# A change to a kernel

A Trainium2 kernel in Tile for eight cores. Each change is traced through the code before it is run; then its result is given, and at the end why.

## The inputs

From the reference program:

~~~python
kernel_name = 'mk_seq_postln_d1_jaxref_r8_1ad984'
~~~

The reference program's inputs, by name, type and shape, before any split over the cores:

~~~text
L0_attn_x: bfloat16 [8, 512, 256]
L0_attn_Wq: bfloat16 [256, 256]
L0_attn_Wk: bfloat16 [64, 256]
L0_attn_Wv: bfloat16 [64, 256]
L0_attn_Wo: bfloat16 [256, 256]
L0_ffn_w_gate: bfloat16 [256, 1024]
L0_ffn_w_up: bfloat16 [256, 1024]
L0_ffn_w_down: bfloat16 [1024, 256]
~~~

## The kernel

This version passes the check below.

~~~python
import numpy as np
import ml_dtypes
import concourse.bass as bass
import concourse.tile as tile
from concourse import mybir
BF = mybir.dt.bfloat16
F32 = mybir.dt.float32
A = mybir.AluOpType
F = mybir.ActivationFunctionType
SCALE = 8.0 ** -0.5
EPS = 1e-5
S_MAX = 76.0
NQM = 3
S, D, H, G = 512, 256, 32, 8
SETS = [(0, 0), (0, 1), (0, 2), (1, 0), (1, 1), (1, 2), (2, 0), (2, 1)]
DUM = (10, 4, 24, 4, 0, 0, 10)
BLOCKS = [(0, 128), (128, 128), (256, 128), (384, 64), (448, 64)]
def input_shard_spec():
    return {"L0_attn_x": (("core_a", "core_b", "hbm"), None, None)}
def _consts():
    ident = np.eye(128, dtype=np.float32)
    pq = np.zeros((128, 256), np.float32)
    for i in range(3):
        for r in range(4):
            for d in range(8):
                rho, col = 32 * i + 8 * r + d, 32 * r + 8 * i + d
                pq[rho, col] = 1.0
                e, sgn = (d - 4, 1.0) if d >= 4 else (d + 4, -1.0)
                pq[32 * i + 8 * r + e, 128 + col] = sgn
    pkv = np.zeros((128, 192), np.float32)
    for g in range(G):
        for d in range(8):
            c = 8 * g + d
            pkv[c, c] = 1.0
            e, sgn = (d - 4, 1.0) if d >= 4 else (d + 4, -1.0)
            pkv[8 * g + e, 64 + c] = sgn
            pkv[64 + c, 128 + c] = 1.0
    sel = np.zeros((128, 8, 128), np.float32)
    ones = np.zeros((128, 24), np.float32)
    par_of = (np.arange(128) // 32) % 2
    ones[:, 16] = par_of == 0
    ones[:, 17] = par_of == 1
    for s, (t, i) in enumerate(SETS):
        for r in range(4):
            for d in range(8):
                sel[8 * s + d, s, 32 * r + 8 * i + d] = 1.0
                sel[64 + 8 * s + d, s, 32 * r + 8 * i + d] = 1.0
            ones[32 * r + 24 + i, 2 * s + r % 2] = 1.0
            ones[32 * r + 27 + i, 2 * s + r % 2] = 1.0
    ksel = np.zeros((128, 8), np.float32)
    for c in range(128):
        ksel[c, c % 64 // 8] = 1.0 / (8.0 * S_MAX ** 2)
    blk = np.kron(np.eye(16), np.ones((8, 8))).astype(np.float32)
    inv = 1.0 / 10000.0 ** (np.arange(0, 8, 2, dtype=np.float32) / 8)
    fr = np.einsum("i,j->ij", np.arange(S, dtype=np.float32), inv.astype(np.float32))
    emb = np.concatenate([fr, fr], -1)
    cos = np.tile(np.cos(emb).T, (16, 1))
    sin = np.tile(np.sin(emb).T, (16, 1))
    kcs = np.concatenate([cos[:64], sin[64:]], 0)
    return ident, pq, pkv, ones, cos, sin, kcs, sel, ksel, blk
def kernel(tc, ins, outs):
    nc = tc.nc
    out = outs[0]
    x = ins["L0_attn_x"]
    ident, pq, pkv, ones, cos, sin, kcs, sel, ksel, blk = _consts()
    bf = ml_dtypes.bfloat16
    cat = lambda *ps: np.ascontiguousarray(np.concatenate(ps, 1))
    c_a = nc.inline_tensor(cat(ident, pkv, ksel).astype(bf), name="c_a")
    c_b = nc.inline_tensor(cat(kcs).astype(bf), name="c_b")
    c_c = nc.inline_tensor(cat(pq, cos[:, :128], sin[:, :128], sel[:, 0, :], blk).astype(bf), name="c_c")
    c_d = nc.inline_tensor(cat(cos[:, 128:], sin[:, 128:]).astype(bf), name="c_d")
    c_e = nc.inline_tensor(cat(sel[:, 1:].reshape(128, 896)).astype(bf), name="c_e")
    c_f = nc.inline_tensor(np.ascontiguousarray(ones), name="c_f")
    import contextlib
    with contextlib.ExitStack() as es:
        cp = es.enter_context(tc.tile_pool(name="const", bufs=1))
        wp = es.enter_context(tc.tile_pool(name="work", bufs=2))
        pp = es.enter_context(tc.tile_pool(name="probs", bufs=4))
        psS = es.enter_context(tc.tile_pool(name="psS", bufs=2, space=bass.MemoryType.PSUM))
        psM = es.enter_context(tc.tile_pool(name="psM", bufs=4, space=bass.MemoryType.PSUM))
        ms = contextlib.ExitStack()
        ms.enter_context(tc.manual_schedule(engines={mybir.EngineType.PE, mybir.EngineType.Activation, mybir.EngineType.DVE, mybir.EngineType.Pool}))
        ca = cp.tile([128, 328], BF, name="ca")
        kcst = cp.tile([128, S], BF, name="kcst")
        cc_ = cp.tile([128, 768], BF, name="cc_")
        trig = cp.tile([128, 2, 384], BF, name="trig")
        ce = cp.tile([128, 896], BF, name="ce")
        selt = ce[:, 0:896].rearrange("p (a s) -> p a s", a=7)
        onesf = cp.tile([128, 24], F32, name="onesf")
        xs = cp.tile([128, 4, D], BF, name="xs")
        wq = cp.tile([96, 3, D], BF, name="wq")
        wkv = cp.tile([128, D], BF, name="wkv")
        wo = cp.tile([128, 2, D], BF, name="wo")
        wg = cp.tile([128, 2, 1024], BF, name="wg")
        wu = cp.tile([128, 2, 1024], BF, name="wu")
        wd = cp.tile([128, 2, 4, D], BF, name="wd")
        xv = x[0, :, :].rearrange("(t p) d -> p t d", p=128)
        nc.scalar.dma_start(out=ca[:], in_=c_a[:, :])
        nc.sync.dma_start(out=wkv[:64, :], in_=ins["L0_attn_Wk"][:, :])
        nc.sync.dma_start(out=wkv[64:, :], in_=ins["L0_attn_Wv"][:, :])
        nc.scalar.dma_start(out=xs[:, 0:2, :], in_=xv[:, 0:2, :])
        nc.sync.dma_start(out=xs[:, 2:4, :], in_=xv[:, 2:4, :])
        nc.scalar.dma_start(out=kcst[:], in_=c_b[:, :])
        nc.sync.dma_start(out=wq[:, 0:2, :], in_=ins["L0_attn_Wq"][0:192, :].rearrange("(t p) d -> p t d", p=96))
        nc.sync.dma_start(out=cc_[:], in_=c_c[:, :])
        nc.sync.dma_start(out=onesf[:], in_=c_f[:, :])
        nc.sync.dma_start(out=wq[:64, 2, :], in_=ins["L0_attn_Wq"][192:256, :])
        nc.sync.dma_start(out=ce[:], in_=c_e[:, :])
        nc.sync.dma_start(out=trig[:], in_=c_d[:, :].rearrange("p (a s) -> p a s", a=2))
        nc.sync.dma_start(out=wo[:], in_=ins["L0_attn_Wo"][:, :].rearrange("(t p) d -> p t d", p=128))
        nc.sync.dma_start(out=wg[:], in_=ins["L0_ffn_w_gate"][:, :].rearrange("(t p) i -> p t i", p=128))
        nc.sync.dma_start(out=wu[:], in_=ins["L0_ffn_w_up"][:, :].rearrange("(t p) i -> p t i", p=128))
        nc.sync.dma_start(out=wd[:], in_=ins["L0_ffn_w_down"][:, :].rearrange("(h j r) n -> j h r n", h=2, r=4))
        idt = ca[:, 0:128]
        pkvt = ca[:, 128:320]
        pqt = cc_[:, 0:256]
        trig0 = cc_[:, 256:512].rearrange("p (a s) -> p a s", a=2)
        sel0 = cc_[:, 512:640]
        blkt = cc_[:, 640:768]
        kselt = ca[:, 320:328]
        zero = cp.tile([128, 512], BF, name="zero")
        nc.vector.memset(zero[:], 0.0)
        mhalf = cp.tile([128, 1], F32, name="mhalf")
        nc.gpsimd.memset(mhalf[:], -0.5)
        id2 = cp.tile([128, 128], BF, name="id2")
        nc.gpsimd.tensor_scalar(id2[:], idt, 2.0, None, op0=A.mult)
        xT = cp.tile([128, 2, S], BF, name="xT")
        wqT = cp.tile([128, 3, 2, 256], BF, name="wqT")
        wkvT = cp.tile([128, 2, 192], BF, name="wkvT")
        woT = cp.tile([128, 2, D], BF, name="woT")
        woP = cp.tile([128, 2, D], BF, name="woP")
        wop = cp.tile([128, 2, 2, 128], BF, name="wop")
        QT = cp.tile([128, 3, S], BF, name="QT")
        KR = cp.tile([128, S], BF, name="KR")
        KF = cp.tile([128, 8, S], BF, name="KF")
        KPa = cp.tile([128, 9, 2, S], BF, name="KPa")
        KP = [[KPa[:, i, j, :] for j in range(2)] for i in range(8)]
        V = cp.tile([128, 4, G + 1, 9], BF, name="V")
        nc.gpsimd.memset(V[:, :, 0:G, 8:9], 1.0)
        sqk = cp.tile([128, S], BF, name="sqk")
        km = cp.tile([128, 1], BF, name="km")
        kr = cp.tile([128, 1], F32, name="kr")
        cl = cp.tile([128, 1], F32, name="cl")
        qm = cp.tile([128, NQM], F32, name="qm")
        fl = cp.tile([128, NQM], BF, name="fl")
        sqa = cp.tile([128, 128], BF, name="sqa")
        QG = cp.tile([128, 3, 128], BF, name="QG")
        QG1 = cp.tile([128, 128], BF, name="QG1")
        fli = cp.tile([1, 1], mybir.dt.int32, name="fli")
        onesb = cp.tile([128, 1], BF, name="onesb")
        nc.gpsimd.memset(onesb[:], 1.0)
        tiny = cp.tile([128, 1], BF, name="tiny")
        nc.gpsimd.memset(tiny[:], 1e-20)
        work = [0.0]
        def mm(o_, l_, r_, start, stop):
            nc.tensor.matmul(o_, l_, r_, start=start, stop=stop)
            n = 1
            for k in r_.shape[1:]:
                n *= k
            work[0] += n * l_.shape[0] / 128.0
        def tr(o_, i_, id_):
            nc.tensor.transpose(o_, i_, id_)
            work[0] += i_.shape[1] * i_.shape[0] / 128.0
        def warm(dst, n):
            if n <= 0:
                return
            nc.tensor.matmul(dst, zero[:, 0:128], zero[:, 0:n], start=True, stop=True)
            work[0] += n
        du = psM.tile([128, 512], F32, name="du", tag="om")
        for _ in range(6):
            warm(du[:], 512)
        pkw = psM.tile([128, 2, 192], F32, name="pkw", tag="om")
        for kt in range(2):
            mm(pkw[:, kt, :], wkv[:, kt * 128:(kt + 1) * 128], pkvt, True, True)
        nc.vector.tensor_copy(wkvT[:], pkw[:])
        pt = [psM.tile([128, 2, 256], BF, name="ptx", tag="om") for _ in range(2)]
        for hf in range(2):
            for tt in range(2):
                for kt in range(2):
                    tr(pt[hf][:, kt, tt * 128:(tt + 1) * 128], xs[:, 2 * hf + tt, kt * 128:(kt + 1) * 128], idt)
        nc.vector.tensor_copy(xT[:, :, 0:256], pt[0][:])
        nc.scalar.copy(xT[:, :, 256:512], pt[1][:])
        scA = psS.tile([128, 1024], F32, name="sc", tag="sc")
        scB = psS.tile([128, 1024], F32, name="sc", tag="sc")
        def wq_t(t, dst):
            n = 96 if t < 2 else 64
            for kt in range(2):
                mm(dst[:, kt * 256:(kt + 1) * 256], wq[:n, t, kt * 128:(kt + 1) * 128], pqt[:n, :], True, True)
        def q_mm(t, c0, cn, da, dr):
            for o_, lo in ((da, 0), (dr, 128)):
                for kt in range(2):
                    mm(o_, wqT[:, t, kt, lo:lo + 128], xT[:, kt, c0:c0 + cn], kt == 0, kt == 1)
        def q_rope(dst, pa, pr, shape, cos_, sin_, between=lambda: None):
            ta = wp.tile([128, 384], BF, name="ta")
            tb = wp.tile([128, 384], BF, name="tb")
            n = 1
            for k in shape:
                n *= k
            va, vb = ta[:, 0:n], tb[:, 0:n]
            if len(shape) == 2:
                va, vb = (v.rearrange("p (t q) -> p t q", t=shape[0]) for v in (va, vb))
            nc.vector.tensor_tensor(va, pa, cos_, op=A.mult)
            nc.vector.tensor_tensor(vb, pr, sin_, op=A.mult)
            between()
            nc.vector.tensor_tensor(dst, va, vb, op=A.add)
        pka = psM.tile([128, 512], F32, name="pka", tag="om")
        for hf in range(2):
            for kt in range(2):
                mm(pka[:, hf * 256:(hf + 1) * 256], wkvT[:, kt, 0:128], xT[:, kt, hf * 256:(hf + 1) * 256], kt == 0, kt == 1)
        for hf in range(2):
            cs = slice(hf * 256, (hf + 1) * 256)
            nc.vector.tensor_tensor(KR[:, cs], pka[:, cs], kcst[:, cs], op=A.mult)
        for hf in range(2):
            cs = slice(hf * 256, (hf + 1) * 256)
            nc.vector.tensor_tensor(sqk[:, cs], KR[:, cs], KR[:, cs], op=A.mult)
        wq_t(0, scA[:, 0:512])
        nc.scalar.copy(wqT[:, 0].rearrange("p k c -> p (k c)"), scA[:, 0:512])
        w1 = psM.tile([128, 512], F32, name="w1", tag="om")
        w2 = psM.tile([128, 512], F32, name="w2", tag="om")
        wq_t(1, w1[:])
        nc.scalar.copy(wqT[:, 1].rearrange("p k c -> p (k c)"), w1[:])
        pk = psM.tile([128, 512], F32, name="pk", tag="om")
        kmp = psM.tile([128, 512], F32, name="kmp", tag="om")
        mm(pk[:], sel0, KR[:], True, True)
        q_mm(0, 0, 128, scB[:, 0:128], scB[:, 128:256])
        mm(kmp[:, 127:128], idt, tiny[:], True, True)
        for kt in range(4):
            mm(kmp[:, 8 * kt:8 * kt + 8], sqk[:, kt * 128:(kt + 1) * 128], kselt, True, True)
        nc.vector.tensor_reduce(km[:], kmp[:, 0:32], axis=mybir.AxisListType.X, op=A.max)
        wq_t(2, w2[:])
        mm(kmp[:, 128:256], km[:, 0:1].to_broadcast([128, 128]), idt, True, True)
        nc.scalar.activation(sqa[:], scB[:, 0:128], F.Square)
        nc.scalar.activation(KP[0][0], pk[:], F.Identity, scale=onesf[:, 16:17], bias=onesf[:, 0:1])
        nc.scalar.activation(KP[0][1], pk[:], F.Identity, scale=onesf[:, 17:18], bias=onesf[:, 1:2])
        mm(kmp[:, 256:384], blkt, sqa[:], True, True)
        q_rope(QT[:, 0, 0:128], scB[:, 0:128], scB[:, 128:256], (128,), trig0[:, 0, :], trig0[:, 1, :],
               lambda: nc.vector.tensor_reduce(kr[:], kmp[:, 127:256], axis=mybir.AxisListType.X, op=A.max))
        nc.vector.reciprocal(cl[:], kr[:])
        def gate(dst, n2, src):
            nc.vector.scalar_tensor_tensor(dst, n2, cl[:], src, op0=A.is_le, op1=A.mult)
        def qmax(k, n2):
            nc.vector.tensor_reduce(qm[:, k:k + 1], n2, axis=mybir.AxisListType.X, op=A.max)
        gate(QG[:, 0, :], kmp[:, 256:384], QT[:, 0, 0:128])
        nc.vector.tensor_copy(wqT[:, 2].rearrange("p k c -> p (k c)"), w2[:])
        qmax(0, kmp[:, 256:384])
        for _ in range(3):
            warm(scA[:, 512:1024], 512)
        sqs = [cp.tile([128, 384], BF, name="sqs%d" % t) for t in range(3)]
        def n2_tile():
            return psM.tile([128, 384], F32, name="n2", tag="om")
        def norms_b():
            n2 = n2_tile()
            qv = QT[:, 1:3, 0:128]
            nc.vector.tensor_tensor(sqs[2][:, 0:256].rearrange("p (t q) -> p t q", t=2), qv, qv, op=A.mult)
            yield
            mm(n2[:, 0:256], blkt, sqs[2][:, 0:256], True, True)
            gate(QG[:, 1:3, :], n2[:, 0:256].rearrange("p (t q) -> p t q", t=2), qv)
            qmax(1, n2[:, 0:256])
        def square(t):
            nc.vector.tensor_tensor(sqs[t][:], QT[:, t, 128:512], QT[:, t, 128:512], op=A.mult)
        def norm_first():
            yield
            n2 = n2_tile()
            mm(n2[:, 0:128], blkt, sqs[0][:, 0:128], True, True)
            gate(QG1[:], n2[:, 0:128], QT[:, 0, 128:256])
            square(1)
            nc.gpsimd.tensor_tensor(sqs[1][:], sqs[1][:], sqs[0][:], op=A.add)
        def norm_last():
            yield
            n2 = n2_tile()
            mm(n2[:], blkt, sqs[1][:], True, False)
            mm(n2[:], blkt, sqs[2][:], False, True)
            qmax(2, n2[:])
            nc.vector.tensor_scalar(fl[:], qm[:], cl[:], None, op0=A.is_gt)
            mids.append(any_flag())
        def any_flag():
            yield
            ct = psM.tile([1, NQM], F32, name="ct", tag="om")
            mm(ct[:], onesb[:], fl[:], True, True)
            nc.vector.tensor_reduce(fli[:], ct[:], axis=mybir.AxisListType.X, op=A.max)
        def start(g):
            next(g)
            mids.append(g)
        def setup_rest():
            def kp_set(s, tag, engs):
                pk = psM.tile([128, 512], F32, name="pk", tag="om")
                mm(pk[:], selt[:, s - 1, :], KR[:], True, True)
                nc.vector.tensor_copy(KF[:, s, :], pk[:])
                for par in range(2):
                    engs[par].tensor_scalar(KP[s][par], KF[:, s, :], onesf[:, 16 + par:17 + par], onesf[:, 2 * s + par:2 * s + par + 1], op0=A.mult, op1=A.add)
            kp_set(1, "u", (nc.vector, nc.gpsimd))
            pv = psM.tile([128, 4, 64], F32, name="pv", tag="om")
            for kt in range(4):
                for k2 in range(2):
                    mm(pv[:, kt, :], xT[:, k2, kt * 128:(kt + 1) * 128], wkvT[:, k2, 128:192], k2 == 0, k2 == 1)
            nc.vector.tensor_copy(V[:, :, 0:G, 0:8], pv[:].rearrange("p k (g d) -> p k g d", g=G))
            yield
            kp_set(2, "om", (nc.gpsimd, nc.gpsimd))
            yield
            pa = psM.tile([128, 4, 128], F32, name="pa", tag="om")
            for t in (1, 2):
                q_mm(t, 0, 128, pa[:, t - 1, :], pa[:, t + 1, :])
            q_rope(QT[:, 1:3, 0:128], pa[:, 0:2, :], pa[:, 2:4, :], (2, 128), *(trig0[:, k:k + 1, :].to_broadcast([128, 2, 128]) for k in range(2)))
            nb = norms_b()
            next(nb)
            yield
            kp_set(3, "om", (nc.gpsimd, nc.gpsimd))
            yield
            tag = ["g", "u"]
            next(nb, None)
            for step in (4, "q0", 5, 6, "q1", 7, "q2"):
                if isinstance(step, int):
                    kp_set(step, "om", (nc.vector if step == 6 else nc.gpsimd, nc.gpsimd))
                    if step == 6:
                        square(0)
                    elif step == 7:
                        start(norm_first())
                else:
                    t = int(step[1])
                    pa = psM.tile([128, 384], F32, name="pa", tag="om")
                    pr = psM.tile([128, 384], F32, name="pr", tag="om")
                    for o_, lo in ((pa, 0), (pr, 128)):
                        for kt in range(2):
                            mm(o_[:], wqT[:, t, kt, lo:lo + 128], xT[:, kt, 128:512], kt == 0, kt == 1)
                        if lo == 0:
                            yield
                    q_rope(QT[:, t, 128:512], pa[:], pr[:], (384,), trig[:, 0, :], trig[:, 1, :])
                    if t == 2:
                        square(2)
                        mids.append(norm_last())
                yield
            pt = psM.tile([128, 2, D], BF, name="pto", tag="om")
            for kt in range(2):
                for ot in range(2):
                    tr(pt[:, kt, ot * 128:(ot + 1) * 128], wo[:, ot, kt * 128:(kt + 1) * 128], idt)
            nc.vector.tensor_copy(woT[:], pt[:])
            for ot in range(2):
                nc.gpsimd.tensor_copy(wop[:, ot].rearrange("p r (j d) -> p r j d", d=8), wo[:, ot, :].rearrange("p (j r d) -> p r j d", r=2, d=8))
            for _ in range(8):
                yield
            pt = psM.tile([128, 2, D], BF, name="ptp", tag="om")
            for par in range(2):
                for ot in range(2):
                    tr(pt[:, par, ot * 128:(ot + 1) * 128], wop[:, ot, par, :], idt)
            nc.vector.tensor_copy(woP[:], pt[:])
        def qsrc(chunk, t, p, b0, bn):
            if chunk < 16:
                return QG[p:p + 64, t, :]
            if chunk <= GATE + 1:
                return QG1[p:p + 64, :]
            return QT[p:p + 64, t, b0:b0 + bn]
        def scores(chunk, pad):
            bi, b0, bn, heads, last = chunks[chunk]
            sc = psS.tile([128, 1024], F32, name="sc", tag="sc")
            if pad > 0:
                warm(sc[:, 0:pad], pad)
            fill_scores(sc, heads, lambda t, p: qsrc(chunk, t, p, b0, bn))
            return sc
        def fill_scores(sc, heads, q_of):
            scv = sc[:].rearrange("p (b k q) -> p b k q", b=2, k=4)
            s, r = divmod(heads[0], 4)
            if len(heads) == 4:
                for kt in range(4):
                    for par in range(2):
                        for b in range(2):
                            p = 64 * b
                            mm(scv[:, b, kt, 64 * par:64 * par + 64], KP[s][par][p:p + 64, kt * 128:(kt + 1) * 128], q_of(SETS[s][0], p), True, True)
                return
            for kt in range(4):
                for b in range(2):
                    p = 64 * b
                    mm(scv[:, b, kt, :], KP[s][r][p:p + 64, kt * 128:(kt + 1) * 128], q_of(SETS[s][0], p), True, True)
        def exp(sc):
            pr = pp.tile([128, 1024], BF, name="pr")
            nc.scalar.activation(pr[:], sc[:], F.Exp, scale=SCALE)
            return pr[:].rearrange("p (b k n) -> p b k n", b=2, k=4)
        def av(o, pr, heads, bn):
            for b in range(2):
                h = heads[0] + 2 * b
                for kt in range(4):
                    mm(o[:, h if bn == 128 else h // 2, :], pr[:, b, kt, :], V[:, kt, h // 4, :], kt == 0, kt == 3)
        def ln_stats(y, n, eps, between=lambda: None):
            st = wp.tile([128, 6], F32, name="st")
            mv = wp.tile([128, 2], F32, name="mv")
            ve = wp.tile([128, 1], F32, name="ve")
            rs = wp.tile([128, 1], F32, name="rs")
            nc.vector.bn_stats(st[:n, :], y)
            between()
            nc.vector.bn_aggr(mv[:n, :], st[:n, :])
            between()
            nc.vector.tensor_scalar(ve[:n, :], mv[:n, 1:2], eps, None, op0=A.add)
            nc.gpsimd.tensor_tensor(rs[:n, :], ve[:n, :], mhalf[:n, :], op=A.pow)
            return mv, rs
        def ln_apply(dst, y, n, mr):
            nc.vector.tensor_scalar(dst, y, mr[0][:n, 0:1], mr[1][:n, :], op0=A.subtract, op1=A.mult)
        def act_apply(dst, y, n, mr):
            nm = wp.tile([128, 1], F32, name="nm")
            nc.gpsimd.tensor_scalar(nm[:n, :], mr[0][:n, 0:1], mr[1][:n, :], -1.0, op0=A.mult, op1=A.mult)
            nc.scalar.activation(dst, y, F.Identity, scale=mr[1][:n, :], bias=nm[:n, :])
        ffn_done = [0]
        tail = [False]
        fill = [lambda: None]
        def post(bi, o):
            b0 = BLOCKS[bi][0]
            def gap(n=1):
                for _ in range(n):
                    yield
            rd = wp.tile([128, H], F32, name="rd")
            on = wp.tile([128, 256], BF, name="on")
            nc.vector.reciprocal(rd[:], o[:, 0:H, 8])
            nc.vector.tensor_tensor(on[:].rearrange("p (h d) -> p h d", d=8), o[:, 0:H, 0:8], rd[:].unsqueeze(2).to_broadcast([128, H, 8]), op=A.mult)
            yield
            yield from gap(2 if bi else 1)
            pt = psM.tile([128, 2, 128], BF, name="pt2", tag="om")
            for kt in range(2):
                tr(pt[:, kt, :], on[:, kt * 128:(kt + 1) * 128], idt)
            oT = wp.tile([128, 2, 128], BF, name="oT")
            nc.vector.tensor_copy(oT[:], pt[:])
            yield from gap()
            pw = psM.tile([128, D], F32, name="pwo", tag="om")
            for kt in range(2):
                mm(pw[:, kt * 128:(kt + 1) * 128], xT[:, kt, b0:b0 + 128], idt, kt == 0, False)
            for kt in range(2):
                mm(pw[:], oT[:, kt, :], woT[:, kt, :], False, kt == 1)
            x1 = wp.tile([128, D], BF, name="x1", bufs=3)
            mr = ln_stats(pw[:], 128, EPS)
            yield
            ln_apply(x1[:], pw[:], 128, mr)
            yield from gap(2)
            pt = psM.tile([128, 2, 128], BF, name="pt3", tag="om")
            for kt in range(2):
                tr(pt[:, kt, :], x1[:, kt * 128:(kt + 1) * 128], idt)
            x1T = wp.tile([128, 2, 128], BF, name="x1T")
            nc.vector.tensor_copy(x1T[:], pt[:])
            yield
            while ffn_done[0] < bi:
                yield
            hs = []
            for hf in range(2):
                pg = psM.tile([128, 512], F32, name="pg", tag="om")
                pgv = pg[:].rearrange("p (r q) -> p r q", r=4)
                for r0 in (0, 2):
                    gate_up(pgv, wg, [(hf, r0), (hf, r0 + 1)], r0, x1T, 0, 128)
                    yield
                th = wp.tile([128, 512], F32, name="th")
                nc.scalar.activation(th[:], pg[:], F.Tanh, scale=0.5)
                pu = psM.tile([128, 512], F32, name="pu", tag="om")
                puv = pu[:].rearrange("p (r q) -> p r q", r=4)
                gate_up(puv, wu, [(hf, 0), (hf, 1)], 0, x1T, 0, 128)
                yield
                gate_up(puv, wu, [(hf, 2), (hf, 3)], 2, x1T, 0, 128)
                if hf == 1 and tail[0]:
                    yield
                g1 = wp.tile([128, 512], F32, name="g1")
                h = wp.tile([128, 512], F32, name="h", bufs=4)
                a = wp.tile([128, 512], F32, name="a", bufs=4)
                nc.vector.scalar_tensor_tensor(g1[:], th[:], 1.0, pg[:], op0=A.add, op1=A.mult)
                if hf == 1 and tail[0]:
                    yield
                nc.vector.tensor_tensor(h[:], g1[:], pu[:], op=A.mult)
                if hf == 1 and tail[0]:
                    yield
                if hf == 1 and tail[0]:
                    nc.scalar.activation(a[:], h[:], F.Abs)
                else:
                    absolute(a, h)
                if hf == 1:
                    ffn_done[0] += 1
                yield
                hh = wp.tile([128, 1, 4, 128], BF, name="hh", tag="hh", bufs=3)
                for _ in sparsify(hh, h, a, 1, 128, nc.gpsimd):
                    if hf == 1 and tail[0]:
                        yield
                hs.append(hh)
            yield
            pd = psM.tile([128, D], F32, name="pd", tag="om")
            for kt in range(2):
                mm(pd[:, kt * 128:(kt + 1) * 128], x1T[:, kt, :], id2[:], kt == 0, False)
            for hf in range(2):
                for r in range(4):
                    mm(pd[:], hs[hf][:, 0, r, :], wd[:, hf, r, :], False, hf == 1 and r == 3)
                    if r == 1:
                        yield
                if hf == 0:
                    yield from gap(3 if not tail[0] else 1)
            ob = cp.tile([128, D], BF, name="ob%d" % bi)
            mr = ln_stats(pd[:], 128, 4 * EPS, fill[0])
            yield
            if tail[0]:
                act_apply(ob[:], pd[:], 128, mr)
            else:
                ln_apply(ob[:], pd[:], 128, mr)
            yield
            send(bi, ob, b0, 128)
        def heads64(o):
            nc.vector.reciprocal(rd3[:], o[:, 0:16, 8])
            nc.vector.tensor_tensor(on3[:].rearrange("p (h d) -> p h d", d=8), o[:, 0:16, 0:8],
                                    rd3[:].unsqueeze(2).to_broadcast([128, 16, 8]), op=A.mult)
        def residual64(pw, xt, b0, ident_):
            for kt in range(2):
                mm(pw[:64, kt * 128:(kt + 1) * 128], xt[:, kt, b0:b0 + 64], ident_, kt == 0, False)
        def project64(dst, w, xt, half):
            for kt in range(2):
                for k in range(8):
                    hf, r = divmod(k, 4)
                    if half is None or hf == half:
                        lead = kt == 0 and k == 0
                        end = kt == 1 and k == 7
                        mm(dst[:, 64 * k:64 * k + 64], w[:, kt, bass.ds(hf * 512 + r, 128, step=4)], xt[:, kt, 0:64],
                           lead, end)
        def post64(bi, o):
            b0 = BLOCKS[bi][0]
            heads64(o)
            yield
            pt = psM.tile([128, 128], BF, name="pt2", tag="om")
            tr(pt[:], on3[:], idt)
            nc.vector.tensor_copy(oT3[:], pt[:])
            yield
            pw = psM.tile([128, D], F32, name="pwo", tag="om")
            residual64(pw, xT, b0, idt)
            for par in range(2):
                mm(pw[:64, :], oT3[:, 64 * par:64 * par + 64], woP[:, par, :], False, par == 1)
            x1 = wp.tile([128, D], BF, name="x1", bufs=3)
            mr = ln_stats(pw[:64, :], 64, EPS)
            yield
            ln_apply(x1[:64, :], pw[:64, :], 64, mr)
            yield
            pt = psM.tile([128, 2, 64], BF, name="pt3", tag="om")
            for kt in range(2):
                tr(pt[:, kt, :], x1[:64, kt * 128:(kt + 1) * 128], idt[:64, :64])
            x1T = cp.tile([128, 2, 64], BF, name="x1Tm")
            nc.vector.tensor_copy(x1T[:], pt[:])
            yield
            while ffn_done[0] < bi:
                yield
            pg = psM.tile([128, 512], F32, name="pg", tag="om")
            project64(pg, wg, x1T, None)
            th = wp.tile([128, 512], F32, name="th")
            silu = tail[0]
            if silu:
                nc.scalar.activation(th[:], pg[:], F.Silu)
            else:
                nc.scalar.activation(th[:], pg[:], F.Tanh, scale=0.5)
            yield
            pu = psM.tile([128, 512], F32, name="pu", tag="om")
            project64(pu, wu, x1T, None)
            h = wp.tile([128, 512], F32, name="h", bufs=4)
            a = wp.tile([128, 512], F32, name="a", bufs=4)
            if silu:
                nc.vector.scalar_tensor_tensor(h[:], th[:], 2.0, pu[:], op0=A.mult, op1=A.mult)
            else:
                g1 = wp.tile([128, 512], F32, name="g1")
                nc.vector.scalar_tensor_tensor(g1[:], th[:], 1.0, pg[:], op0=A.add, op1=A.mult)
                yield
                nc.vector.tensor_tensor(h[:], g1[:], pu[:], op=A.mult)
            yield
            if tail[0]:
                nc.scalar.activation(a[:], h[:], F.Abs)
            else:
                absolute(a, h)
            ffn_done[0] += 1
            yield
            hh = wp.tile([128, 2, 4, 64], BF, name="hh", tag="hh", bufs=3)
            yield from sparsify(hh, h, a, 2, 64, nc.gpsimd)
            yield
            pd = psM.tile([128, D], F32, name="pd", tag="om")
            residual64(pd, x1T, 0, id2[:])
            for hf in range(2):
                for r in range(4):
                    mm(pd[:64, :], hh[:, hf, r, :], wd[:, hf, r, :], False, hf == 1 and r == 3)
            ob = cp.tile([64, D], BF, name="ob%d" % bi)
            mr = ln_stats(pd[:64, :], 64, 4 * EPS, fill[0])
            yield
            act_apply(ob[:], pd[:64, :], 64, mr)
            yield
            send(bi, ob, b0, 64)
        def absolute(a, h):
            i32 = mybir.dt.int32
            nc.vector.tensor_scalar(a[:].bitcast(i32), h[:].bitcast(i32), 0x7FFFFFFF, None, op0=A.bitwise_and)
        def gate_up(dst, w, tiles, k0, x1T, q0, qn):
            for k, (hf, r) in enumerate(tiles):
                for kt in range(2):
                    mm(dst[:, k0 + k, :], w[:, kt, bass.ds(hf * 512 + r, 128, step=4)], x1T[:, kt, q0:q0 + qn], kt == 0, kt == 1)
        def sparsify(hh, h, a, g, n, eng):
            av_ = a[:].rearrange("p (g u v q) -> p g u v q", g=g, u=2, v=2)
            mx = wp.tile([128, 256], F32, name="mx")
            mn = wp.tile([128, 256], F32, name="mn")
            mxv, mnv = (t[:].rearrange("p (g u q) -> p g u q", g=g, u=2) for t in (mx, mn))
            lo = wp.tile([128, 128], F32, name="lo")
            hi = wp.tile([128, 128], F32, name="hi")
            th2 = wp.tile([128, 128], F32, name="th2")
            lov, hiv = (t[:].rearrange("p (g q) -> p g q", g=g) for t in (lo, hi))
            mk = wp.tile([128, g, 4, n], BF, name="mk", tag="mk")
            a4, h4 = (t[:].rearrange("p (g r q) -> p g r q", g=g, r=4) for t in (a, h))
            thb = th2[:].rearrange("p (g q) -> p g q", g=g).unsqueeze(2).to_broadcast([128, g, 4, n])
            nc.vector.tensor_tensor(mxv, av_[:, :, :, 0, :], av_[:, :, :, 1, :], op=A.max)
            yield
            nc.vector.tensor_tensor(mnv, av_[:, :, :, 0, :], av_[:, :, :, 1, :], op=A.min)
            yield
            nc.vector.tensor_tensor(lov, mxv[:, :, 0], mxv[:, :, 1], op=A.min)
            yield
            nc.vector.tensor_tensor(hiv, mnv[:, :, 0], mnv[:, :, 1], op=A.max)
            yield
            nc.vector.tensor_tensor(th2[:], lo[:], hi[:], op=A.max)
            yield
            nc.vector.tensor_tensor(mk[:], a4, thb, op=A.is_ge)
            yield
            if eng is None:
                for k in range(g):
                    nc.vector.tensor_tensor(hh[:, k], mk[:, k], h4[:, k], op=A.mult)
            else:
                for k in range(g):
                    eng.tensor_tensor(hh[:, k], mk[:, k], h4[:, k], op=A.mult)
        def send(i, ob, t0, n):
            ev = every[i]
            coll.remote_dma_broadcast_einops(ev[:], ob[:], remote_sem=coll.sems[i], repeat="R p f -> S p R f")
            coll.wait_inc(coll.sems[i], 16, acquire=[ev[:]])
            nc.sync.dma_start(out=out[:, t0:t0 + n, :].rearrange("r p f -> p r f"), in_=ev[:])
        x1T3 = cp.tile([128, 2, 64], BF, name="x1T3")
        oT3 = cp.tile([128, 128], BF, name="oT3")
        on3 = cp.tile([128, 128], BF, name="on3")
        rd3 = cp.tile([128, 16], F32, name="rd3")
        def last_block(b0, o, s2):
            dz = psS.tile([128, 1024], F32, name="dz", tag="sc")
            pt = psS.tile([128, 4, 128], BF, name="ptl", tag="sc")
            def dummy(n, dst=None, w=128):
                for _ in range(n):
                    warm((dz if dst is None else dst)[:, 0:w], w)
            heads64(o)
            pw = psM.tile([128, D], F32, name="pwo", tag="om")
            residual64(pw, xT, b0, idt)
            dummy(DUM[0])
            tr(pt[:, 0, :], on3[:], idt)
            nc.scalar.copy(oT3[:], pt[:, 0, :])
            sw = wp.tile([128, 1], F32, name="sw")
            nc.scalar.activation(sw[:], mhalf[:], F.Silu)
            s2()
            dummy(DUM[1])
            for par in range(2):
                mm(pw[:64, :], oT3[:, 64 * par:64 * par + 64], woP[:, par, :], False, par == 1)
            mr = ln_stats(pw[:64, :], 64, EPS)
            s2(2)
            dummy(DUM[2])
            x1 = wp.tile([128, D], BF, name="x1", bufs=3)
            for kt in range(2):
                cs = slice(kt * 128, kt * 128 + 128)
                ln_apply(x1[:64, cs], pw[:64, cs], 64, mr)
                px = pt[:, 1 + kt, 0:64]
                tr(px, x1[:64, cs], idt[:64, :64])
                nc.scalar.copy(x1T3[:, kt, :], px)
            dummy(DUM[3])
            s2(2)
            gt = psS.tile([128, 512], F32, name="gt", tag="sc")
            ut = psM.tile([128, 512], F32, name="ut", tag="om")
            th = wp.tile([128, 512], F32, name="th")
            project64(gt, wg, x1T3, None)
            nc.scalar.activation(th[:], gt[:], F.Silu)
            project64(ut, wu, x1T3, None)
            s2(2)
            h = wp.tile([128, 512], F32, name="h", bufs=4)
            a = wp.tile([128, 512], F32, name="a", bufs=4)
            hh = wp.tile([128, 2, 4, 64], BF, name="hh", tag="hh", bufs=3)
            nc.vector.scalar_tensor_tensor(h[:], th[:], 2.0, ut[:], op0=A.mult, op1=A.mult)
            absolute(a, h)
            du = psM.tile([128, 512], F32, name="dut", tag="om")
            dummy(1, du, 512)
            fill[0] = lambda: None
            for k, _ in enumerate(sparsify(hh, h, a, 2, 64, None)):
                if k in (1, 3):
                    s2()
                    dummy(DUM[6] // 2, du, 512)
            pd = psM.tile([128, D], F32, name="pd", tag="om")
            residual64(pd, x1T3, 0, id2[:])
            for hf in range(2):
                for r in range(4):
                    mm(pd[:64, :], hh[:, hf, r, :], wd[:, hf, r, :], False, hf == 1 and r == 3)
            s2(12)
            ob = cp.tile([64, D], BF, name="ob4")
            mr = ln_stats(pd[:64, :], 64, 4 * EPS)
            ln_apply(ob[:], pd[:64, :], 64, mr)
            send(4, ob, b0, 64)
        every = [cp.tile([n, 8, D], BF, name="every%d" % i) for i, n in enumerate((128, 128, 128, 64, 64))]
        coll = es.enter_context(tc.collective(replica_groups=[list(range(8))], shared_outs=[e[:] for e in every], sems=5))
        chunks = []
        for bi, (b0, bn) in enumerate(BLOCKS):
            if bn == 128:
                hl = [[4 * s + par, 4 * s + par + 2] for s in range(8) for par in range(2)]
            else:
                hl = [[4 * s + r for r in range(4)] for s in range(8)]
            for heads in hl:
                chunks.append((bi, b0, bn, heads, heads is hl[-1]))
        def exact_block():
            nc.gpsimd.memset(KPa[:, 8], 0.0)
            nc.gpsimd.memset(V[:, :, G, :], 0.0)
            M = cp.tile([128, 4, 32], BF, name="M")
            Kx = cp.tile([128, 3, 2, S], BF, name="Kx")
            Qx = cp.tile([128, 128], BF, name="Qx")
            mx = cp.tile([128, 12], F32, name="mxq")
            lo = cp.tile([128, 12], F32, name="loq")
            nc.gpsimd.memset(M[:], 0.0)
            sc = psS.tile([128, 1024], F32, name="sc", tag="sc")
            hi_v = M[:, :, 24:27]
            lo_v = M[:, :, 27:30]
            with tc.For_i(0, 4) as qb:
                with tc.For_i(0, 3) as t:
                    nc.vector.tensor_copy(Kx[:], KPa[:, bass.ds(t * 3, 3), :, :])
                    nc.vector.tensor_copy(Qx[:], QT[:, bass.ds(t, 1), bass.ds(qb * 128, 128)].squeeze(1))
                    for r in range(4):
                        p = 64 * (r // 2)
                        for i in range(3):
                            d = sc[:, i % 2 * 512:i % 2 * 512 + 512]
                            nc.tensor.matmul(d, Qx[p:p + 64, :], Kx[p:p + 64, i, r % 2, :], start=True, stop=True)
                            nc.vector.tensor_reduce(mx[:, 3 * r + i:3 * r + i + 1], d, axis=mybir.AxisListType.X, op=A.max)
                    mv = mx[:].rearrange("p (r i) -> p r i", r=4)
                    nc.vector.tensor_scalar(hi_v, mv, -1.0, None, op0=A.mult)
                    nc.vector.tensor_tensor(lo[:].rearrange("p (r i) -> p r i", r=4), mv, hi_v, op=A.add)
                    nc.vector.tensor_scalar(lo_v, lo[:].rearrange("p (r i) -> p r i", r=4), -1.0, None, op0=A.mult)
                    pm = psM.tile([128, 128], BF, name="pm", tag="om")
                    nc.tensor.transpose(pm[:], M[:].rearrange("p r c -> p (r c)"), idt)
                    qd = QT[:, bass.ds(t, 1), bass.ds(qb * 128, 128)].squeeze(1)
                    nc.vector.tensor_tensor(qd, Qx[:], pm[:], op=A.add)
            o = os_[0]
            with tc.For_i(0, 3) as t:
                nc.vector.tensor_copy(Qx[:], QT[:, bass.ds(t, 1), 0:128].squeeze(1))
                with tc.For_i(0, 3) as i:
                    nc.vector.tensor_copy(Kx[:, 0, :, :], KPa[:, bass.ds(t * 3 + i, 1), :, :].squeeze(1))
                    for par in range(2):
                        scv = sc[:].rearrange("p (b k q) -> p b k q", b=2, k=4)
                        for kt in range(4):
                            for b in range(2):
                                p = 64 * b
                                nc.tensor.matmul(scv[:, b, kt, :], Kx[p:p + 64, 0, par, kt * 128:(kt + 1) * 128], Qx[p:p + 64, :], start=True, stop=True)
                        pr = cp.tile([128, 2, 4, 128], BF, name="prx%d" % par)
                        nc.scalar.activation(pr[:].rearrange("p b k q -> p (b k q)"), sc[:], F.Exp, scale=SCALE)
                        for b in range(2):
                            for kt in range(4):
                                nc.tensor.matmul(o[:, bass.ds(t * 12 + i * 4 + (par + 2 * b), 1), :].squeeze(1), pr[:, b, kt, :],
                                                 V[:, kt, bass.ds(t * 3 + i, 1), :].squeeze(1), start=kt == 0, stop=kt == 3)
            for c in (GATE - 2, GATE - 1, GATE, GATE + 1):
                bi, b0, bn, heads, last = chunks[c]
                dst = sc if c <= GATE else ahead[0]
                fill_scores(dst, heads, lambda t, p: QT[p:p + 64, t, b0:b0 + bn])
                if c <= GATE:
                    nc.scalar.activation(prs[c].rearrange("p b k n -> p (b k n)"), sc[:], F.Exp, scale=SCALE)
        LAG = 2
        GATE = 18
        os_, prs, ahead = {}, {}, []
        active, mids = [setup_rest()], []
        def advance():
            run(active)
        def run(gens):
            for g in reversed(list(gens)):
                if next(g, "end") == "end":
                    gens.remove(g)
        def do_av(c):
            bi, b0, bn, heads, last = chunks[c]
            if bi not in os_:
                os_[bi] = psM.tile([128, H + 4, 9], F32, name="o", tag="om")
            av(os_[bi], prs.pop(c), heads, bn)
            if last and 0 < bi < 4:
                active.append((post if bi < 3 else post64)(bi, os_[bi]))
        for c, (bi, b0, bn, heads, last) in enumerate(chunks):
            pad = 0 if c in (0, GATE - 1, GATE + 2) else int(min(512, max(0, (1050 if c < 13 else 1250 if c < 22 else 1100) - work[0])))
            work[0] = -pad
            if c == GATE:
                v = nc.values_load(fli[0:1, 0:1], min_val=0, max_val=384)
            prs[c] = exp(ahead.pop() if c == GATE + 1 else scores(c, pad))
            if c == GATE:
                dum = psM.tile([128, 512], F32, name="dum", tag="om")
                warm(dum[:], 512)
                ahead.append(scores(c + 1, 0))
                warm(dum[:], 512)
                with tc.If(v > 0, preferred_fallthrough_block=False):
                    exact_block()
                active.append(post(0, os_[0]))
            run(mids)
            if c >= LAG:
                do_av(c - LAG)
            if c < len(chunks) - 1:
                advance()
        tail[0] = True
        def s2(n=1):
            for _ in range(n):
                advance()
        s2()
        do_av(62)
        s2()
        do_av(63)
        last_block(BLOCKS[4][0], os_[4], s2)
        assert not active
        ms.close()
~~~

## The check

Each version is built for the chip and then run in the instruction-level simulator with its race detector on. The run must end, and the outputs must be finite and agree with the reference within bounds. A version can fail by a data race, a semaphore race, a deadlock, NaN or inf, wrong values, a read of memory that it has not written, or a refusal by the build. The simulator fills memory that was never written with NaN and refuses most reads of bytes that still belong to an earlier tile. Tile gives a tile its slot at its first write; tiles of one tag take their slots in the order in which the code first writes them, while other ready work may be reordered; a deadlock over slots is found when the kernel is built. The race detector takes semaphore waits and drains, with what follows from them, as order. Queue order serves between TensorE's matmuls and transposes, except in the row-tile case below; on another engine it does not order a compute instruction's write after an earlier compute instruction's read, whatever the distance. It also counts as data races, when nothing orders them, two engines on one PSUM bank and 32-partition quadrant, reads included; two matmuls from different row tiles of one tiling mode into one bank and quadrant; and two Pool instructions in which different Q7 cores both read or both write the same 16 partitions, the cores being counted from each operand's start partition. A wait on an engine's compute instruction covers its earlier compute instructions. Most reads of SBUF or PSUM bytes last written under another tensor's name are refused, padding included.

## Change 1, to the kernel above

~~~diff
--- before.py
+++ after.py
@@ -14,7 +14,7 @@
 S, D, H, G = 512, 256, 32, 8
 SETS = [(0, 0), (0, 1), (0, 2), (1, 0), (1, 1), (1, 2), (2, 0), (2, 1)]
 DUM = (10, 4, 24, 4, 0, 0, 10)
-BLOCKS = [(0, 128), (128, 128), (256, 128), (384, 64), (448, 64)]
+BLOCKS = [(0, 128), (128, 128), (256, 64), (320, 64), (384, 64), (448, 64)]
 def input_shard_spec():
     return {"L0_attn_x": (("core_a", "core_b", "hbm"), None, None)}
 def _consts():
@@ -410,7 +410,7 @@
             nc.vector.reciprocal(rd[:], o[:, 0:H, 8])
             nc.vector.tensor_tensor(on[:].rearrange("p (h d) -> p h d", d=8), o[:, 0:H, 0:8], rd[:].unsqueeze(2).to_broadcast([128, H, 8]), op=A.mult)
             yield
-            yield from gap(2 if bi else 1)
+            yield from gap(1)
             pt = psM.tile([128, 2, 128], BF, name="pt2", tag="om")
             for kt in range(2):
                 tr(pt[:, kt, :], on[:, kt * 128:(kt + 1) * 128], idt)
@@ -426,7 +426,7 @@
             mr = ln_stats(pw[:], 128, EPS)
             yield
             ln_apply(x1[:], pw[:], 128, mr)
-            yield from gap(2)
+            yield from gap(1)
             pt = psM.tile([128, 2, 128], BF, name="pt3", tag="om")
             for kt in range(2):
                 tr(pt[:, kt, :], x1[:, kt * 128:(kt + 1) * 128], idt)
@@ -482,7 +482,7 @@
                     if r == 1:
                         yield
                 if hf == 0:
-                    yield from gap(3 if not tail[0] else 1)
+                    yield from gap(1)
             ob = cp.tile([128, D], BF, name="ob%d" % bi)
             mr = ln_stats(pd[:], 128, 4 * EPS, fill[0])
             yield
@@ -493,9 +493,12 @@
             yield
             send(bi, ob, b0, 128)
         def heads64(o):
+            rd3 = wp.tile([128, 16], F32, name="rd3")
+            on3 = wp.tile([128, 128], BF, name="on3")
             nc.vector.reciprocal(rd3[:], o[:, 0:16, 8])
             nc.vector.tensor_tensor(on3[:].rearrange("p (h d) -> p h d", d=8), o[:, 0:16, 0:8],
                                     rd3[:].unsqueeze(2).to_broadcast([128, 16, 8]), op=A.mult)
+            return on3
         def residual64(pw, xt, b0, ident_):
             for kt in range(2):
                 mm(pw[:64, kt * 128:(kt + 1) * 128], xt[:, kt, b0:b0 + 64], ident_, kt == 0, False)
@@ -510,7 +513,8 @@
                            lead, end)
         def post64(bi, o):
             b0 = BLOCKS[bi][0]
-            heads64(o)
+            on3 = heads64(o)
+            oT3 = wp.tile([128, 128], BF, name="oT3")
             yield
             pt = psM.tile([128, 128], BF, name="pt2", tag="om")
             tr(pt[:], on3[:], idt)
@@ -528,13 +532,15 @@
             pt = psM.tile([128, 2, 64], BF, name="pt3", tag="om")
             for kt in range(2):
                 tr(pt[:, kt, :], x1[:64, kt * 128:(kt + 1) * 128], idt[:64, :64])
-            x1T = cp.tile([128, 2, 64], BF, name="x1Tm")
+            x1T = wp.tile([128, 2, 64], BF, name="x1Tm")
             nc.vector.tensor_copy(x1T[:], pt[:])
             yield
             while ffn_done[0] < bi:
                 yield
             pg = psM.tile([128, 512], F32, name="pg", tag="om")
-            project64(pg, wg, x1T, None)
+            project64(pg, wg, x1T, 0)
+            yield
+            project64(pg, wg, x1T, 1)
             th = wp.tile([128, 512], F32, name="th")
             silu = tail[0]
             if silu:
@@ -543,7 +549,9 @@
                 nc.scalar.activation(th[:], pg[:], F.Tanh, scale=0.5)
             yield
             pu = psM.tile([128, 512], F32, name="pu", tag="om")
-            project64(pu, wu, x1T, None)
+            project64(pu, wu, x1T, 0)
+            yield
+            project64(pu, wu, x1T, 1)
             h = wp.tile([128, 512], F32, name="h", bufs=4)
             a = wp.tile([128, 512], F32, name="a", bufs=4)
             if silu:
@@ -551,7 +559,8 @@
             else:
                 g1 = wp.tile([128, 512], F32, name="g1")
                 nc.vector.scalar_tensor_tensor(g1[:], th[:], 1.0, pg[:], op0=A.add, op1=A.mult)
-                yield
+                if tail[0]:
+                    yield
                 nc.vector.tensor_tensor(h[:], g1[:], pu[:], op=A.mult)
             yield
             if tail[0]:
@@ -561,17 +570,21 @@
             ffn_done[0] += 1
             yield
             hh = wp.tile([128, 2, 4, 64], BF, name="hh", tag="hh", bufs=3)
-            yield from sparsify(hh, h, a, 2, 64, nc.gpsimd)
+            for _ in sparsify(hh, h, a, 2, 64, nc.gpsimd):
+                if tail[0]:
+                    yield
             yield
             pd = psM.tile([128, D], F32, name="pd", tag="om")
             residual64(pd, x1T, 0, id2[:])
             for hf in range(2):
                 for r in range(4):
                     mm(pd[:64, :], hh[:, hf, r, :], wd[:, hf, r, :], False, hf == 1 and r == 3)
+                if hf == 0:
+                    yield
             ob = cp.tile([64, D], BF, name="ob%d" % bi)
             mr = ln_stats(pd[:64, :], 64, 4 * EPS, fill[0])
             yield
-            act_apply(ob[:], pd[:64, :], 64, mr)
+            (act_apply if tail[0] else ln_apply)(ob[:], pd[:64, :], 64, mr)
             yield
             send(bi, ob, b0, 64)
         def absolute(a, h):
@@ -617,16 +630,14 @@
             coll.wait_inc(coll.sems[i], 16, acquire=[ev[:]])
             nc.sync.dma_start(out=out[:, t0:t0 + n, :].rearrange("r p f -> p r f"), in_=ev[:])
         x1T3 = cp.tile([128, 2, 64], BF, name="x1T3")
-        oT3 = cp.tile([128, 128], BF, name="oT3")
-        on3 = cp.tile([128, 128], BF, name="on3")
-        rd3 = cp.tile([128, 16], F32, name="rd3")
+        oT3 = cp.tile([128, 128], BF, name="oT3l")
         def last_block(b0, o, s2):
             dz = psS.tile([128, 1024], F32, name="dz", tag="sc")
             pt = psS.tile([128, 4, 128], BF, name="ptl", tag="sc")
             def dummy(n, dst=None, w=128):
                 for _ in range(n):
                     warm((dz if dst is None else dst)[:, 0:w], w)
-            heads64(o)
+            on3 = heads64(o)
             pw = psM.tile([128, D], F32, name="pwo", tag="om")
             residual64(pw, xT, b0, idt)
             dummy(DUM[0])
@@ -675,12 +686,12 @@
                 for r in range(4):
                     mm(pd[:64, :], hh[:, hf, r, :], wd[:, hf, r, :], False, hf == 1 and r == 3)
             s2(12)
-            ob = cp.tile([64, D], BF, name="ob4")
+            ob = cp.tile([64, D], BF, name="ob5")
             mr = ln_stats(pd[:64, :], 64, 4 * EPS)
             ln_apply(ob[:], pd[:64, :], 64, mr)
-            send(4, ob, b0, 64)
-        every = [cp.tile([n, 8, D], BF, name="every%d" % i) for i, n in enumerate((128, 128, 128, 64, 64))]
-        coll = es.enter_context(tc.collective(replica_groups=[list(range(8))], shared_outs=[e[:] for e in every], sems=5))
+            send(5, ob, b0, 64)
+        every = [cp.tile([n, 8, D], BF, name="every%d" % i) for i, n in enumerate((128, 128, 64, 64, 64, 64))]
+        coll = es.enter_context(tc.collective(replica_groups=[list(range(8))], shared_outs=[e[:] for e in every], sems=6))
         chunks = []
         for bi, (b0, bn) in enumerate(BLOCKS):
             if bn == 128:
@@ -747,9 +758,10 @@
         os_, prs, ahead = {}, {}, []
         active, mids = [setup_rest()], []
         def advance():
-            run(active)
-        def run(gens):
-            for g in reversed(list(gens)):
+            run(active, late[0])
+        late = [False]
+        def run(gens, oldest=False):
+            for g in list(gens) if oldest else reversed(list(gens)):
                 if next(g, "end") == "end":
                     gens.remove(g)
         def do_av(c):
@@ -757,8 +769,8 @@
             if bi not in os_:
                 os_[bi] = psM.tile([128, H + 4, 9], F32, name="o", tag="om")
             av(os_[bi], prs.pop(c), heads, bn)
-            if last and 0 < bi < 4:
-                active.append((post if bi < 3 else post64)(bi, os_[bi]))
+            if last and 0 < bi < 5:
+                active.append((post if bi < 2 else post64)(bi, os_[bi]))
         for c, (bi, b0, bn, heads, last) in enumerate(chunks):
             pad = 0 if c in (0, GATE - 1, GATE + 2) else int(min(512, max(0, (1050 if c < 13 else 1250 if c < 22 else 1100) - work[0])))
             work[0] = -pad
@@ -776,6 +788,7 @@
             run(mids)
             if c >= LAG:
                 do_av(c - LAG)
+            late[0] = c >= 42
             if c < len(chunks) - 1:
                 advance()
         tail[0] = True
@@ -786,6 +799,6 @@
         do_av(62)
         s2()
         do_av(63)
-        last_block(BLOCKS[4][0], os_[4], s2)
+        last_block(BLOCKS[5][0], os_[5], s2)
         assert not active
         ms.close()
~~~

### Trace

1. The diff, in order.
- `BLOCKS`: block 2 becomes (256,64), and (320,64) is added, giving six blocks.
- `post`: three `gap` counts shrink.
- `heads64`: `rd3` and `on3` now come from `wp` and `on3` is returned. `post64` takes `oT3` and `x1Tm` from `wp`.
- `post64`: `project64` is called as half 0, yield, half 1, for `pg` and `pu`. Some yields become conditional, one is added inside the `pd` group, and `ln_apply` is used before the tail.
- Last block: SBUF `oT3l`, `ob5`, `send(5,...)`. `every` gets six tiles and `sems=6`.
- `run` may go oldest first, from c=42. The `post`/`post64` split moves to `bi < 2`.

2. Chunk indices. Blocks 0 and 1 give 16 chunks each and four blocks give 8 each, so 64 in total. The literals `do_av(62)`, `do_av(63)` and `c in (0, GATE - 1, GATE + 2)` still fit. Chunks 16 to 19, which `exact_block` redoes, all lie in block 1 as before. Block 2 now uses `QT[p:p + 64, t, 256:320]`, and `q_rope` filled columns 128:512 by c=13. For bn=64, `o[:, h // 2, :]` with h=4s+2b lands on 2s+b, 0 to 15, which is what `o[:, 0:16, 8]` reads. Closed.

3. Does the split projection accumulate properly? `lead = kt == 0 and k == 0` and `end = kt == 1 and k == 7`. Half 0 runs k=0..3: its first matmul has `first_mm`, and by the Trainium skill's PSUM page that clears the bits over the whole 2 KiB bank on the quadrants written. Here M is 128, so all four are covered. Columns 64..255 are then overwritten at kt=0 and added to at kt=1. Half 1 has no start, but columns 256..511 still have clear bits, so kt=0 overwrites and kt=1 adds. Between halves other generators write only their own tiles, and two live tiles never share a bank. `pg` is first read after half 1. The sums are right.

4. Generator timing. `post(0)` makes its first call at c=18, reaches `pg` at 24, sets `ffn_done`=1 at 31, opens `pd` at 33 and sends at 38. `post(1)` starts at 33: `pw` 36, `pg` 39, `pu` 41, second `pg` 43, second `pu` 45, `ffn_done`=2 at 46, `pd` 48, apply 52, send 53. `post64(2)` starts at 41: `pt2` 42, `pw` 43, apply 44, `pt3` 45. At 46 oldest-first order lets `post(1)` set 2 first, so `pg` starts at 46; `pu` 48, `g1`/`h` 49, `ffn_done`=3 at 50, `pd` 52, apply 54, send 55. `post64(3)` starts at 49: `pg` 54, `pu` 56, `ffn_done`=4 at 58, `pd` 60, apply 62. `post64(4)` starts at 57: `pt3` 61, `pg` half 0 at 62.

5. Could five "om" tiles be live in the four slots? `o` tiles: os1 c=18..33, os2 34..41, os3 42..49, os4 50..57, os5 58 to the end.
- c=22: os1, `pw`, `ptp`: three.
- c=36: os2, `pd`, `pw`: three.
- c=41: `post64(2)` reads os2 for the last time while `pg` and `pu` live: three.
- c=45: os3, `pg`, `pu`, `pt3`, with `pw` last read at 44: four.
- c=48: os3, `pd` of block 1, `pg` and `pu` of block 2: four.
- c=52: `post(1)` reads its `pd` last, before block 2's `pd` is written; os4, `pw` and that `pd` remain: three.
- c=60: os5, `pw`, `pd`: three.

The count never exceeds four, and the issue order on the engines is this same code order, so no slot cycle forms.

6. The tail. `s2()` runs `pg` half 1 and Silu, and sends block 3. After `do_av(62)`, `pu` half 0 runs with os5, `pg` finished. In `last_block`, `heads64(o)` ends os5; `pw` joins `pu`; `s2()` does half 1 and `h`. `s2(2)` gives Abs and the first sparsify step, the next two pairs give steps 2 to 5, k=1 gives step 6, and k=3 finishes `hh`. `s2(12)` then does `pd` half 0, half 1 with statistics, apply and send, and ends. So `assert not active` holds. "om" there holds `du` and two `pd` tiles: fine.

7. Is `silu` consistent? `silu = tail[0]` is stored at call 7. Blocks 2 and 3 take Tanh and `g1`; block 4 takes Silu with factor 2. Both give twice silu times up, matched by `id2` and `4 * EPS`. The other `tail[0]` tests only choose yields or equivalent operations.

8. Two-slot `wp` tags. `x1Tm` is live 45..52, 53..60 and from 61 on. Even if it shared with `x1T` (block 1, 38..48), two are live at most. `on3` lives one step; `oT3` likewise. `hh` (three slots): block 1 writes at 43 and 47 and reads up to 51, where block 2's is written, so three slots are enough. `st`/`mv`/`ve`/`rs`: at 51 blocks 1 and 3 both hold one, both applied at 52, and block 2 takes the next at 53. `h` and `a` have four slots. In the tail `th` of block 4 is read in the first `s2()` of `last_block`, before its own `th` is written.

9. Names. `post64` and `last_block` bind a local `on3`; `last_block` reads the outer `oT3`, written by `nc.scalar.copy(oT3[:], pt[:, 0, :])` before use. Output tiles are `ob0` to `ob5`, all distinct. `every` sizes (128,128,64,64,64,64) match each `ob`, and token ranges 0..512 are covered once. Each send uses its own `coll.sems[i]`, one wait of 16. Space: about 4.5 KiB more for `every5` and `ob5`, and about 1.6 KiB in `wp`, on a total around 161 KiB: far from the limit.

10. New operands. `ln_apply` reads PSUM as its one tensor input on VectorE and writes SBUF bf16: legal. The `pd` group with a yield inside is safe because only the residual's kt=0 has start, and no other group uses that bank. Matmuls there have K=128, so no row-tile pair arises. ScalarE and VectorE both read `pg`, and Tile serialises a same-bank pair.

11. Weighing. No step found a fault. The riskiest access is half 1 of `project64`, without a start; it is closed by the whole-bank clear from `lead`. Next is the slot count of exactly four at c=45 and 48, closed by `ln_apply` reading `pw` at 44 and by os2 ending at 41. The sixth collective semaphore rests on an unseen builder, which is the remaining doubt. A pass is expected.

Verdict before the run: it passes the check (chance of passing: 86 in 100).

### Result

The version passed the check.

## Why change 1 passed

A near version deadlocked:

~~~text
concourse.bass_interp.DeadlockException: Deadlock detected!
Tile pt2_2011 (needed by I-2012, InstMatmult from kernel.py::162) is waiting for a slot of tag 'om' of pool 'psM' (bufs=4); all of that tag's slots are held by o_2002, pd_1935, pg_1874, pu_1972.
If the tiles on a line above must be live at the same time, raise bufs= for their tag or give some of them another tag.
Core 0, ins I-2013, InstTensorCopy from kernel.py::521 deadlocked waiting for instruction I-2012, InstMatmult from kernel.py::162 to complete in instruction I-2013
Core 0, ins I-2014, InstMatmult from kernel.py::156 deadlocked waiting for instruction I-2012, InstMatmult from kernel.py::162 to start in instruction I-2014
[cut]
~~~

From that version to this one:

~~~diff
--- before.py
+++ after.py
@@ -759,7 +759,8 @@
         active, mids = [setup_rest()], []
         def advance():
-            run(active)
-        def run(gens):
-            for g in reversed(list(gens)):
+            run(active, late[0])
+        late = [False]
+        def run(gens, oldest=False):
+            for g in list(gens) if oldest else reversed(list(gens)):
                 if next(g, "end") == "end":
                     gens.remove(g)
@@ -788,4 +789,5 @@
             if c >= LAG:
                 do_av(c - LAG)
+            late[0] = c >= 42
             if c < len(chunks) - 1:
                 advance()
~~~

The closest place is the four slots of tag `om` in `psM` at c=50. There `os_[4]` takes its first write, and `post64(3)` asks for `pt2` while block 1's `pd` is live from c=48 until its apply at c=52. A slot remains only if at least one of block 2's `pg` and `pu` has already been read for the last time.

`late[0] = c >= 42` with `list(gens) if oldest` ensures that. At c=46 `post(1)` raises `ffn_done[0]` to 2 before `post64(2)` tests `while ffn_done[0] < bi`, so `pg` starts at 46, `pu` at 48, and `g1` and `h` read them at 49. At c=50 three tiles are live: `o`, `pd`, `pt2`.

Newest first, `post64(2)` tests at 46 too early: `pg` 47, `pd` of block 1 48, `pu` 49, `o` 50. That is the numeric order of the message's holders: pg_1874, pd_1935, pu_1972, o_2002, then pt2_2011. At 50 `post64(3)` also runs first, so its transpose I-2012 precedes in TensorE's code order the second half of `pu`, after which `g1` and `h` would free `pg` and `pu`. The block numbers are derived from this count; the message gives names only.

The deciding rule, a request placed ahead of the work that frees its slot, comes from the message and the code's `manual_schedule`. The near version yields no program.

On a chip. No chip run of this version is shown, and a pass in the simulator leaves that open.

The trace in hindsight. The forecast was right. Steps 4 and 5 decided it: step 4 names the oldest-first order at c=46, and step 5 counts at most four live tiles. Recounted, c=45 holds `os_[3]`, `pg`, `pu`, `pt3`, and c=48 holds `os_[3]`, `pd`, `pg`, `pu`; c=50 holds three.

Step 11 ranks the split projection above the slot count, though the near run shows the slot count was the place that breaks; step 5 does not work c=50 or the newest-first order. Step 9's space total is an estimate, not a sum in bytes. The result settles for the build and simulator that the space suffices, and it settles step 11's doubt about the sixth semaphore.

To carry over. When a change shortens blocks or alters the order in which interleaved generators advance, list the live tiles of each PSUM tag per trip, in the order the generators run within that trip. Check that the reads freeing a slot are issued before the write that needs it, and that a counter one generator sets is seen by the other in the same trip.
